# A change to a kernel

A Trainium2 kernel in raw Bass. Each change is traced through the code before it is run; then its result is given, and at the end why.

## The inputs

From the reference program:

~~~python
kernel_name = 'mk_decoder_postln_d1_seqx_r4_f8de18'
~~~

The reference program's inputs, by name, type and shape:

~~~text
x: float32 [8, 256, 256]
ctx_1024: float32 [8, 256, 256]
L0_attn_qkv_w: float32 [256, 768]
L0_attn_c1: float32 []
L0_attn_c2: float32 []
L0_attn_conv1_w: float32 [4, 1, 3]
L0_attn_gn_g: float32 [4]
L0_attn_gn_b: float32 [4]
L0_attn_conv2_w: float32 [1, 4, 3]
L0_attn_conv2_b: float32 [1]
L0_attn_ch_w1: float32 [256, 64]
L0_attn_ch_b1: float32 [64]
L0_attn_ch_w2: float32 [64, 256]
L0_attn_ch_b2: float32 [256]
L0_attn_proj_w: float32 [256, 256]
L0_attn_proj_b: float32 [256]
L0_xattn_Wq: float32 [256, 256]
L0_xattn_Wk: float32 [256, 256]
L0_xattn_Wv: float32 [256, 256]
L0_xattn_Wo: float32 [256, 256]
L0_xattn_W1: float32 [256, 256]
L0_xattn_b1: float32 [256]
L0_xattn_W2: float32 [256, 256]
L0_xattn_b2: float32 [256]
L0_xattn_ln1_g: float32 [256]
L0_xattn_ln1_b: float32 [256]
L0_xattn_ln2_g: float32 [256]
L0_xattn_ln2_b: float32 [256]
L0_ffn_in_proj_w: float32 [768, 256]
L0_ffn_in_proj_b: float32 [768]
L0_ffn_out_proj_w: float32 [256, 256]
L0_ffn_out_proj_b: float32 [256]
L0_ffn_ln1_g: float32 [256]
L0_ffn_ln1_b: float32 [256]
L0_ffn_ln2_g: float32 [256]
L0_ffn_ln2_b: float32 [256]
L0_ffn_w_group: float32 [256, 4]
L0_ffn_b_group: float32 [4]
L0_ffn_w_expert: float32 [4, 256, 2]
L0_ffn_b_expert: float32 [4, 2]
L0_ffn_w1: float32 [8, 256, 512]
L0_ffn_b1: float32 [8, 512]
L0_ffn_w2: float32 [8, 512, 256]
L0_ffn_b2: float32 [8, 256]
~~~

## The kernel

This version passes the check below. Parts that the changes do not touch are left out, as marked.

~~~python
from contextlib import ExitStack
import concourse.bass as bass
from concourse import mybir
F32 = mybir.dt.float32
F32R = mybir.dt.float32r
I32 = mybir.dt.int32
ALU = mybir.AluOpType
ACT = mybir.ActivationFunctionType
AX = mybir.AxisListType
P = 128
B, S, D = 8, 256, 256
T = S // P
# ... lines 13 to 33 left out
AD = ALU.add
SU = ALU.subtract
def build(nc, I, out):
# ... lines 37 to 44 left out
    with outer:
        def sbo(name, shape, dt=F32):
            return outer.enter_context(nc.sbuf_tensor(name, shape, dt))
# ... lines 48 to 54 left out
        bank = [outer.enter_context(nc.psum_tensor(f"bank{i}", [P, 512], F32)) for i in range(4)]
        pW = [outer.enter_context(nc.psum_tensor(f"wide{i}", [P, 1024], F32)) for i in range(2)]
        for wide in pW:
# ... lines 58 to 62 left out
        def sbd(name, shape, dt=F32):
            return dense.enter_context(nc.sbuf_tensor(name, shape, dt))
        dw = sbd("dw", [P, WEIGHTS, C, D])
        ahead = {"cin": [sbd(f"cin{l}", [P, T, D]) for l in range(2)], "x": [sbd(f"x{l}", [P, T, D]) for l in range(2)],
                 "pos": sbd("pos", [P, T, D]), "rows": sbd("rows", [P, 11, D]), "brow": sbd("brow", [P, 12]),
# ... lines 68 to 78 left out
        gate_stage(nc, I, sem, ident, nhalf, stat, xsum, chan, wtok, dw, ahead, pT, pD, pS, vT_d)
        next_stage()
        attention_stage(nc, I, sem, ident, nhalf, chan, wtok, logit, dw, w1, b2, ahead, pT, pD, pW,
                        vT_d, xc_d)
        next_stage()
        dense.close()
        moe_stage(nc, I, sem, ident, nhalf, logit, w1, b2, bank, xc_d, out)
        next_stage()
def halves(t):
    return t[:, :, :].rearrange("p a b -> p (a b)")
def plain(pe, out, left, right, start=True, stop=True):
    n = len(left)
    last = None
    for c in range(n):
        last = pe.matmul(out, left[c], right[c], start=(start and c == 0), stop=(stop and c == n - 1))
    return last
def product(pe, out, left, right, start=True, stop=True):
    n = len(left)
    last = None
    for c in range(n):
        (lh, ll), (rh, rl) = left[c], right[c]
        pe.matmul(out, lh, rh, start=(start and c == 0), stop=False)
        pe.matmul(out, lh, rl, start=False, stop=False)
        last = pe.matmul(out, ll, rh, start=False, stop=(stop and c == n - 1))
    return last
class Chain:
    def __init__(self, eng, semaphore, per=0, i=0, base=0):
        self.eng, self.sem, self.per, self.i, self.base, self.n = eng, semaphore, per, i, base, 0
    def __call__(self, ins):
        self.n += 1
        ins.then_inc(self.sem, 1)
        self.eng.wait_ge(self.sem, self.i * self.per + self.base + self.n)
def gate_stage(nc, I, sem, ident, nhalf, stat, xsum, chan, wtok, dw, ahead, pT, pD, pS, vT_d):
    with ExitStack() as ctx:
        def sb(name, shape, dt=F32):
            return ctx.enter_context(nc.sbuf_tensor("g_" + name, shape, dt))
        w = sb("w", [P, C, 3 * D])
        wh = sb("wh", [P, C, 3 * D], F32R)
        wl = sb("wl", [P, C, 3 * D], F32R)
        x = [sb(f"x{l}", [P, T, D]) for l in range(2)]
        xh = [sb(f"xh{l}", [P, C, S], F32R) for l in range(2)]
        xl = [sb(f"xl{l}", [P, C, S], F32R) for l in range(2)]
        vT = [sb(f"vT{l}", [P, C, S]) for l in range(2)]
        bn = [sb(f"bn{l}", [P, T, 2, 6]) for l in range(2)]
        mom = [sb(f"mom{l}", [P, T, 5]) for l in range(2)]
        dk = [sb(f"dk{l}", [P, T, D]) for l in range(2)]
        tick = sb("tick", [P, 1])
        prod = sb("prod", [P, T, D])
        c12 = sb("c12", [P, 2])
        gw = {n: sb(n, s) for n, s in dict(c1w=[32, 3], c2w=[32, 3], gg=[32, 1], gb=[32, 1], cb=[8, 1],
                                           w1=[P, C, R], b1=[R, 1], w2=[R, D], b2=[P, C]).items()}
        pairm = sb("pairm", [32, 32])
        selb = sb("selb", [32, B])
        selq = sb("selq", [32, B])
        t16 = [sb(f"t{i}", [P, NT]) for i in range(5)]
        arep = sb("arep", [P, T, B, CH4])
        apad = sb("apad", [32, S + 2])
        hpad = sb("hpad", [32, S + 2])
        y32 = [sb(f"y{i}", [32, S]) for i in range(6)]
        bn32, mv32 = sb("bn32", [32, 6]), sb("mv32", [32, 2])
        s32 = [sb(f"s32_{i}", [32, 1]) for i in range(8)]
        a8 = [sb(f"a8_{i}", [B, S]) for i in range(7)]
        c8 = [sb(f"c8_{i}", [B, 1]) for i in range(3)]
        hid = sb("hid", [R, B])
        hid0 = sb("hid0", [R, B])
        ze = [sb(f"ze{i}", [P, C, B]) for i in range(3)]
# ... lines 145 to 151 stand in the diff
        x_sum = sem("g_x_sum")
        qk_mm, qk_st, v_mm, v_sb, v_out = lane("qk_mm"), lane("qk_st"), lane("v_mm"), lane("v_sb"), lane("v_out")
        chd, chd2 = sems("chain_stats chain_gates")
        arep_ok, a_tr, st_ok, gm_mm, dev_ok, gv_mm, var_ok, rstd_ok, y_ok, y_mm = sems(
            "arep_ok a_tr st_ok gm_mm dev_ok gv_mm var_ok rstd_ok y_ok y_mm")
        sg_in, sg_ex, sm_in, sm_ex, wt_ok, wt_tr, hid_mm, hid_ok, ch_mm, ch_in, ch_ex = sems(
            "sg_in sg_ex sm_in sm_ex wt_ok wt_tr hid_mm hid_ok ch_mm ch_in ch_ex")
        pX = pS[2:4]
        STAT_STEPS = 8
        block = ctx.enter_context(nc.Block())
        @block.sync
        def _(sp):
            sp.dma_start(w[:, :, :], I["qkv"].rearrange("(c p) n -> p c n", p=P)).then_inc(w_in, 16)
            with sp.Fori(0, PAIRS) as i:
                for l in range(2):
                    sp.wait_ge(x_tr[l], i + 1)
                    sp.dma_start(x[l][:, :, :], I["x"][bass.ds(2 * i + l, 1), :, :].rearrange(
                        "b (t p) d -> p (b t) d", p=P)).then_inc(x_in[l], 16)
            sp.dma_start(c12[:, :], I["c12"].partition_broadcast(P)).then_inc(small_in, 16)
            for n in ("c1w", "c2w", "gg", "gb", "cb", "b1", "w2", "b2"):
                sp.dma_start(gw[n][:, :], I["g_" + n]).then_inc(small_in, 16)
            sp.dma_start(gw["w1"][:, :, :], I["g_w1"].rearrange("(c p) n -> p c n", p=P)).then_inc(small_in, 16)
            for n in ORDER:
                if n not in (W_O, W_OB):
                    sp.dma_start(dw[:, n, :, :], I["wall"][n].rearrange("(c p) n -> p c n", p=P)).then_inc(dw_in, 16)
                    continue
                for c in range(C):
                    for g in range(2):
                        p0 = 64 * g + 32 * c
                        sp.dma_start(dw[p0:p0 + 32, n, :, :],
                                     I["wall"][n].rearrange("(c k g p) n -> c g p k n", c=C, k=C, g=2)[c, g]
                                     ).then_inc(dw_in, 16)
            for l in range(2):
                sp.dma_start(ahead["cin"][l][:, :, :], I["ctx"][l].rearrange("(t p) d -> p t d", p=P)).then_inc(ahead_in, 16)
                sp.dma_start(ahead["x"][l][:, :, :], I["x"][l].rearrange("(t p) d -> p t d", p=P)).then_inc(ahead_in, 16)
            sp.dma_start(ahead["pos"][:, :, :], I["pe"].rearrange("(t p) d -> p t d", p=P)).then_inc(ahead_in, 16)
            sp.dma_start(ahead["rows"][:, :, :], I["rows"][0:11].rearrange("r d -> (r d)").partition_broadcast(P)
                         ).then_inc(ahead_in, 16)
            sp.dma_start(ahead["bfeat"][:, :, :], I["bfeat"]).then_inc(ahead_in, 16)
            sp.dma_start(chunk[:, :], I["chunk"]).then_inc(chunk_in, 16)
            sp.dma_start(ahead["part"][:, :], I["part"]).then_inc(ahead_in, 16)
            sp.dma_start(ahead["brow"][:, :], I["br"].partition_broadcast(P)).then_inc(ahead_in, 16)
            sp.dma_start(ahead["wr"][:, :, :], I["wr"].rearrange("(c p) n -> p c n", p=P)).then_inc(ahead_in, 16)
            sp.wait_ge(ahead_in, 16 * 10)
            sp.wait_ge(dw_in, 16 * DW_LOADS)
        SMALL = 16 * 10
        @block.gpsimd
        def _(pool):
            pool.memset(nhalf[:, :], -0.5).then_inc(mask0, 1)
            pool.memset(ident[:, :], 0.0).then_inc(mask0, 1)
            pool.memset(pairm[:, :], 0.5).then_inc(mask0, 1)
            pool.memset(selb[:, :], 1.0).then_inc(mask0, 1)
            pool.memset(selq[:, :], 0.25).then_inc(mask0, 1)
            pool.wait_ge(mask0, 5)
            pool.affine_select(out=ident[:, :], in_=ident[:, :], compare_op=ALU.not_equal, fill=1.0, base=0,
                               pattern=[[-1, P]], channel_multiplier=1).then_inc(masks, 1)
            pm = pairm[:, :].rearrange("p (g c) -> p g c", c=2)
            pool.affine_select(out=pm, in_=pm, compare_op=ALU.is_ge, fill=0.0, base=0,
                               pattern=[[-2, 16], [0, 2]], channel_multiplier=1).then_inc(masks, 1)
            for m in (selb, selq):
                pool.affine_select(out=m[:, :], in_=m[:, :], compare_op=ALU.is_ge, fill=0.0, base=0,
                                   pattern=[[-CH4, B]], channel_multiplier=1).then_inc(masks, 1)
            pool.wait_ge(masks, 4)
            pool.affine_select(out=pm, in_=pm, compare_op=ALU.is_ge, fill=0.0, base=1,
                               pattern=[[2, 16], [0, 2]], channel_multiplier=-1).then_inc(masks, 1)
# ... lines 217 to 222 stand in the diff
        def _(pe):
            for l in range(2):
                pe.sem_inc(x_tr[l], 1)
                pe.sem_inc(v_mm[l], 1)
            pe.wait_ge(masks, 7)
            pe.wait_ge(w_hi, 1)
            pe.wait_ge(w_lo, 1)
            def turn(i, l):
                pe.wait_ge(x_in[l], 16 * (i + 1))
                pe.wait_ge(x_lo[l], i + 1)
                for c in range(C):
                    for t in range(T):
                        last = pe.transpose(pX[l][:, c * S + t * P:c * S + (t + 1) * P],
                                            x[l][:, t, c * P:(c + 1) * P], ident[:, :])
                last.then_inc(x_tr[l], 1)
            def products(i, l):
                pe.wait_ge(x_hi[l], i + 1)
                pe.wait_ge(x_lo[l], i + 2)
                pe.wait_ge(qk_st[l], i + 1)
                for t in range(T):
                    last = product(pe, (pD[l], pT[l])[t][:, :],
                                   [(xh[l][:, c, t * P:(t + 1) * P], xl[l][:, c, t * P:(t + 1) * P])
                                    for c in range(C)],
                                   [(wh[:, c, 0:2 * D], wl[:, c, 0:2 * D]) for c in range(C)])
                last.then_inc(qk_mm[l], 1)
                pe.wait_ge(v_sb[l], i + 1)
                for m in range(C):
                    cols = slice(2 * D + m * P, 2 * D + (m + 1) * P)
                    last = product(pe, pS[l][:, m * S:(m + 1) * S],
                                   [(wh[:, c, cols], wl[:, c, cols]) for c in range(C)],
                                   [(xh[l][:, c, :], xl[l][:, c, :]) for c in range(C)])
                last.then_inc(v_mm[l], 1)
            for l in range(2):
                turn(0, l)
            with pe.Fori(0, PAIRS - 1) as i:
                for l in range(2):
                    products(i, l)
                    turn(i + 1, l)
            for l in range(2):
                products(PAIRS - 1, l)
            pe.wait_ge(small_in, SMALL)
            pe.wait_ge(x_lo[1], PAIRS + 1)
            pe.wait_ge(x_sum, 2 * PAIRS)
            for c in range(C):
                last = pe.matmul(pS[2][0:R, 0:B], gw["w1"][:, c, :], xsum[:, c, :], start=(c == 0), stop=(c == C - 1))
            last.then_inc(hid_mm, 1)
            pe.wait_ge(hid_ok, 1)
            for c in range(C):
                last = pe.matmul(pS[3][:, c * B:(c + 1) * B], gw["w2"][:, c * P:(c + 1) * P], hid[:, :],
                                 start=True, stop=True)
            last.then_inc(ch_mm, 1)
            pe.wait_ge(arep_ok, 1)
            for t in range(T):
                last = pe.transpose(pT[0][0:32, t * P:(t + 1) * P],
                                    arep[:, t, :, :].rearrange("p b c -> p (b c)"), ident[:, :])
            last.then_inc(a_tr, 1)
            pe.wait_ge(st_ok, 1)
            pe.matmul(pD[0][0:32, 0:1], pairm[:, :], mv32[:, 0:1], start=True, stop=True).then_inc(gm_mm, 1)
            pe.wait_ge(dev_ok, 1)
            pe.matmul(pD[1][0:32, 0:1], pairm[:, :], s32[1][:, :], start=True, stop=True).then_inc(gv_mm, 1)
# ... lines 283 to 290 left out
        def _(act):
            for l in range(2):
                act.sem_inc(v_sb[l], 1)
                act.sem_inc(v_out[l], 1)
# ... lines 295 to 324 left out
        def _(dve):
            for l in range(2):
                dve.sem_inc(qk_st[l], 1)
                dve.sem_inc(x_lo[l], 1)
# ... lines 329 to 441 left out
            dve.wait_ge(chunk_in, 16)
            dve.tensor_copy(ahead["chunk_r"][:, :], chunk[:, :])
R_PROJ, R_B2, R_BV, R_BO, R_XG1, R_XB1, R_XG2, R_XB2, R_FG1, R_FB1, R_FB2, R_FG2 = range(12)
# ... lines 445 to 490 left out
    def at(self, i, k):
        return (i * self.n + (k + 1)) * self.unit + 1
def opened(eng, *lanes):
    for lane in lanes:
        for e in lane:
            eng.sem_inc(e.s, 1)
def attention_stage(nc, I, sem, ident, nhalf, chan, wtok, logit, dw, w1, b2, ahead, pT, pD, pW,
                    vT_d, xc_d):
    with ExitStack() as ctx:
        def sb(name, shape, dt=F32):
            return ctx.enter_context(nc.sbuf_tensor("a_" + name, shape, dt))
        def both(name, shape, dt=F32):
            return [sb(f"{name}{l}", shape, dt) for l in range(2)]
        cin, x, pos, rows, brow, bfeat, chunk_r, part, wr = (
            ahead[n] for n in "cin x pos rows brow bfeat chunk_r part wr".split())
# ... lines 506 to 526 left out
        cin_in, x_in, vT_in = lane("cin_in", 1, 16), lane("x_in", 1, 16), lane("vT_in", 1, 16)
# ... lines 528 to 530 left out
        cin_ok, xb_ok, q_ok, x1b_ok, x2b_ok, x4b_ok, x4f_ok = lanes("cin_ok xb_ok q_ok x1b_ok x2b_ok x4b_ok x4f_ok", 1)
# ... lines 532 to 585 left out
        def _(sp):
            opened(sp, cin_in, x_in, vT_in, x4_w, x5_w, *q_r, *k_r, *max_r)
            def load_cin(i, l):
                sp.dma_start(cin[l][:, :, :], I["ctx"][2 * i + l:2 * i + l + 1, :, :].rearrange(
                    "b (t p) d -> p (b t) d", p=P)).then_inc(cin_in[l].s, 16)
            def load_x(i, l):
                sp.dma_start(x[l][:, :, :], I["x"][2 * i + l:2 * i + l + 1, :, :].rearrange(
                    "b (t p) d -> p (b t) d", p=P)).then_inc(x_in[l].s, 16)
# ... lines 594 to 596 left out
            def stack(i, l, a, x_, hi, lo0, lo, r, tile, hi_rows, lo_row):
                sp.wait_ge(cx_tr[l].s, cx_tr[l].at(i, a - 1))
                sp.wait_ge(hi[l].s, hi[l].at(i, a))
                for row in hi_rows:
                    sp.dma_start(tile[l][third(0, row), :, :].bitcast(F32),
# ... lines 602 to 629 left out
                pass
            def first(i, l, n):
                if n == 5:
                    stack_k(i, l, 0)
                elif n == 14:
                    stack_q(i, l, 0)
            def middle(i, l, n):
                if n == 4 and goes_on(i):
                    sp.wait_ge(tr_cin[l].s, tr_cin[l].at(i, 0))
                    load_cin(i + 1, l)
                    sp.wait_ge(p_rd[l].s, p_rd[l].at(i, 0))
                    load_x(i + 1, l)
                    sp.wait_ge(hi_v[l].s, hi_v[l].at(i, 0))
                    load_v(i + 1, l)
                elif n == 20:
                    stack_k(i, l, 1)
                elif n == 23:
                    stack_q(i, l, 1)
                elif n == 26:
                    sp.wait_ge(x4f_ok[l].s, x4f_ok[l].at(i, 0))
                    sp.dma_start(xc_d[(2 * i + l) * S:(2 * i + l + 1) * S, D:ROW].rearrange("(t p) d -> p t d", p=P),
                                 x1[l][:, :, :]).then_inc(x4_w[l].s, 16)
            def last(i, l, n):
                if n == 5:
                    sp.wait_ge(ln1[l].s, ln1[l].at(i, 1))
                    sp.dma_start(xc_d[(2 * i + l) * S:(2 * i + l + 1) * S, 0:D].rearrange("(t p) d -> p t d", p=P),
                                 x2[l][:, :, :]).then_inc(x5_w[l].s, 16)
            for l in range(2):
                sp.sem_inc(cin_in[l].s, 16)
                sp.sem_inc(x_in[l].s, 16)
                load_v(0, l)
            opened(sp, tr_cin, tr_q, tr_x4, mm_p, mm_w1, mm_w2, mm_r, tr_ao, tr_x2, mm_o, mm_k, mm_v, mm_q, cx_tr, mx_tr)
            for e in (s1, s2, av):
                sp.sem_inc(e.s, 1)
            walk(sp, AT_SP, attention, own, tail, first, middle, last)
            sp.wait_ge(w1_in, 32 * E)
            for l in range(2):
                sp.wait_ge(x4_w[l].s, x4_w[l].at(PAIRS, -1))
                sp.wait_ge(x5_w[l].s, x5_w[l].at(PAIRS, -1))
        @block.gpsimd
        def _(pool):
            opened(pool, cin_ok, xb_ok, rs_ok, q_ok, x1b_ok, x2b_ok, x4b_ok, x4f_ok)
            ones = Chain(pool, ones_ok)
            def set_ones(l):
                for r0 in (32, 96):
                    ones(pool.memset(K[l][r0:r0 + 32, :, :].bitcast(F32), 1.0))
                ones(pool.memset(va[l][:, :, :, :], 1.0))
            def row(r):
                return rows[:, r, :].unsqueeze(1).to_broadcast([P, T, D])
            def full(t):
                return t[:, :, :]
            def power(i, l, k):
                pool.wait_ge(var_ok[l].s, var_ok[l].at(i, k))
                pool.tensor_tensor(rstd[l][:, :], var[l][:, :], nhalf[:, 0:T], ALU.pow).then_inc(rs_ok[l].s, 1)
            def attention(i, l, a, beside):
                for p in range(END + 1):
                    beside(p)
            def own(i, l, a, n):
                pass
            def tail(i, l, a, n):
# ... lines 690 to 702 stand in the diff
                    pool.wait_ge(ln_x1[l].s, ln_x1[l].at(i, 0))
                    pool.wait_ge(mm_o[l].s, mm_o[l].at(i, -1))
                    pool.tensor_tensor(full(q[l]), full(x1[l]), full(pos), AD).then_inc(q_ok[l].s, 1)
                    pool.wait_ge(tr_x4[l].s, tr_x4[l].at(i, -1))
                    pool.tensor_tensor(full(x4[l]), full(x1[l]), row(R_XB2), AD).then_inc(x1b_ok[l].s, 1)
            def middle(i, l, n):
                if n == 4:
                    power(i, l, 1)
                elif n == 5:
                    pool.wait_ge(ln1[l].s, ln1[l].at(i, 0))
                    pool.tensor_tensor(full(q[l]), full(x2[l]), row(R_B2), AD).then_inc(x2b_ok[l].s, 1)
                elif n == 13:
                    power(i, l, 2)
                elif n == 14:
                    power(i, l, 3)
                elif n == 15:
                    pool.wait_ge(ln3[l].s, ln3[l].at(i, 0))
                    pool.tensor_tensor(full(q[l]), full(x4[l]), row(R_BO), AD).then_inc(x4b_ok[l].s, 1)
                    pool.tensor_tensor(full(x1[l]), full(x4[l]), row(R_FB2), AD).then_inc(x4f_ok[l].s, 1)
            def last(i, l, n):
                if n == 4:
                    power(i, l, 4)
            walk(pool, AT_POOL, attention, own, tail, first, middle, last)
        @block.tensor
        def _(pe):
            def turn(l, src, done):
                for c in range(C):
                    for t in range(T):
                        last = pe.transpose(pT[l][:, c * S + t * P:c * S + (t + 1) * P],
                                            src[l][:, t, c * P:(c + 1) * P], ident[:, :])
                last.then_inc(done[l].s, 1)
            def warm(bank, n):
                for _ in range(n):
                    pe.matmul(bank[:, 0:S], ident[:, :], dw[:, W_K, 0, :], start=True, stop=True)
            def residual(l, bank):
                pe.matmul(bank[:, :], ident[:, :], halves(q[l]), start=True, stop=False)
            def by_token(l, src, w, bank, t, start=True):
                return plain(pe, bank[:, t * D:(t + 1) * D], [src[l][:, c, tok(t)] for c in range(C)],
                             [dw[:, w, c, :] for c in range(C)], start, start or t == T - 1)
            def bias(n, bank):
                pe.matmul(bank[:, :], bsplit[:, n, :], chunk_r[:, :], start=True, stop=False)
            def by_feature(l, w, bank, m, start=True):
                return plain(pe, bank[:, m * S:(m + 1) * S], [dw[:, w, c, tok(m)] for c in range(C)],
                             [th[l][:, c, :] for c in range(C)], start, start or m == C - 1)
            def values(i, l, a, g):
                pe.wait_ge(ex.s, ex.at(i, number(l, a) + 2 * g + 1))
                bank = (pT, pD)[g % 2][l]
                if g >= 2:
                    pe.wait_ge(cu_ok[l].s, cu_ok[l].at(i, a * QUADS + g - 2))
                elif g == 0:
                    pe.wait_ge(mx_lo[l].s, mx_lo[l].at(i, 2 * a + HALVES - 1))
                    if a == 0:
                        pe.wait_ge(v_sb[l].s, v_sb[l].at(i, 0))
                    else:
                        pe.wait_ge(va_b[l].s, va_b[l].at(i, 0))
                elif a == 0:
                    pe.wait_ge(q_lo[l].s, q_lo[l].at(i, 0))
                else:
                    pe.wait_ge(va_b[l].s, va_b[l].at(i, 0))
                for kt in range(T):
                    for h in range(4):
                        last = pe.matmul(bank[32 * h:32 * h + 32, 0:S], va[l][:, kt, HC * (h // 2) + 2 * g + h % 2, :],
                                         Ex[g % 2][:, kt, h, :], start=(kt == 0), stop=(kt == T - 1))
                last.then_inc(av.s, 1)
            def scores(r, left, right, rows, l, done):
                jj, t = divmod(r, T)
                for e in range(2):
                    for c in range(C):
                        part_ = slice(64 * c, 64 * c + rows)
                        s = 2 * jj + e
                        last = pe.matmul(pW[r % 2][:, c * 512 + e * S:c * 512 + (e + 1) * S], left[l][part_, s, tok(t)],
                                         right[l][part_, s, :], start=True, stop=True)
                last.then_inc(done.s, 1)
            def attention(i, l, a, beside):
                if i == 0 and a == 0 and l == 0:
# ... lines 778 to 784 stand in the diff
                for r in range(ROUNDS):
                    n = number(l, a) + r
                    if r < 2:
                        pe.wait_ge(ex.s, ex.at(i, max(n - 2, -1)))
                    else:
                        pe.wait_ge(mx.s, mx.at(i, n - 2))
                    scores(r, Q, K, QK_ROWS, l, s1)
                    beside(1 + r)
                for r in range(ROUNDS):
                    n = number(l, a) + r
                    if r % (ROUNDS // HALVES) == 0:
                        h = r // (ROUNDS // HALVES)
                        pe.wait_ge(max_r[h][l].s, max_r[h][l].at(i, a))
                    if r < 2:
                        pe.wait_ge(mx.s, mx.at(i, n + ROUNDS - 2))
                    else:
                        pe.wait_ge(ex.s, ex.at(i, n - 2))
                    scores(r, K, Q, QKM_ROWS, l, s2)
                    beside(1 + SWAP + r)
            def own(i, l, a, n):
                if n < HALVES:
                    turn_maxima(i, l, a, n)
                else:
                    values(i, l, a, n - HALVES)
            def turn_maxima(i, l, a, h):
                pe.wait_ge(mx.s, mx.at(i, number(l, a) + (h + 1) * (ROUNDS // HALVES) - 1))
                if h > 0:
                    pe.wait_ge(mx_lo[l].s, mx_lo[l].at(i, 2 * a + h - 1))
                elif a == 0:
                    pe.wait_ge(hi_q[l].s, hi_q[l].at(i, 0))
                else:
                    pe.wait_ge(q_lo[l].s, q_lo[l].at(i, 1))
                for t in range(T):
                    last = pe.transpose(pT[l][0:HC, h * S + t * P:h * S + (t + 1) * P],
                                        nmax[l][:, t, h * HC:(h + 1) * HC], ident[:, :])
                last.then_inc(mx_tr[l].s, 1)
            def tail(i, l, a, n):
                if n == 0:
                    values(i, l, a, QUADS - 1)
                elif n == 2:
                    pe.wait_ge(cu_ok[l].s, cu_ok[l].at(i, (a + 1) * QUADS - 1))
                    for t in range(T):
                        bank = (pT, pD)[t][l]
                        for g in range(QUADS):
                            last = pe.transpose(bank[:, g * P:(g + 1) * P], cu[:, g, tok(t)], ident[:, :])
                    last.then_inc(cx_tr[l].s, 1)
            def first(i, l, n):
                if n == 0:
                    if i == 0 and l == 0:
                        warm(pW[1], 4)
                    pe.wait_ge(cin_ok[l].s, cin_ok[l].at(i, 0))
                    pe.wait_ge(hi_ao[l].s, hi_ao[l].at(i, -1))
                    turn(l, cin, tr_cin)
                elif n == 2:
                    pe.wait_ge(hi_cin[l].s, hi_cin[l].at(i, 0))
                    pe.wait_ge(cen_o[l].s, cen_o[l].at(i, -1))
                    by_feature(l, W_K, pD[l], 0)
                elif n == 3:
                    by_feature(l, W_K, pD[l], 1).then_inc(mm_k[l].s, 1)
                elif n == 4:
                    by_token(l, th, W_V, pT[l], 0)
# ... lines 846 to 853 left out
                elif n == 10:
                    if i == 0 and l == 0:
                        warm(pW[1], 8)
# ... lines 857 to 867 left out
            def middle(i, l, n):
                if n == 0:
                    warm(pW[0], 2)
# ... lines 871 to 878 left out
                elif n == 6:
                    warm(pT[l], (4, 2)[l])
# ... lines 881 to 915 left out
            def last(i, l, n):
                if n == 0:
                    warm(pW[0], 2)
# ... lines 919 to 927 left out
                elif n == 6:
                    if i == PAIRS - 1 and l == 1:
                        warm(pT[l], 5)
# ... lines 931 to 944 left out
        def _(act):
            opened(act, hi_cin, hi_v, v_sb, hi_q, hi_x2, hi_r, hi_x4, hi_x5, hi_ao, k_hi, q_hi, mx_hi)
            act.sem_inc(ex.s, 1)
            def turned(l, dst, done):
                act.activation(halves(dst[l]), pT[l][:, :], ACT.Copy).then_inc(done[l].s, 1)
            def heads_hi(i, l, x_, bank, mm, r, a, done, tile, hi_rows):
# ... lines 951 to 957 left out
                for row in hi_rows:
                    act.dma_start(tile[l][third(1, row), :, :].bitcast(F32), stage[l][:, x_, 1, 0, :].bitcast(F32)
                                  ).then_inc(r[1][l].s, 16)
            def attention(i, l, a, beside):
                for p in range(1 + SWAP):
                    beside(p)
                for r in range(ROUNDS):
# ... lines 965 to 969 left out
                    act.activation(Ex[g % 2][:, kt, :, :], pW[r % 2][:, :].rearrange("p (h s) -> p h s", h=4),
# ... lines 971 to 1043 left out
        def _(dve):
            opened(dve, p_rd, ln_x1, cen_w, ln2, ln3, va_b, lg_ok, cen_o, ln1, k_lo0, k_lo, q_lo0, q_lo, cx_ok, var_ok,
                   mx_lo, cu_ok)
            dve.sem_inc(mx.s, 1)
# ... lines 1048 to 1073 left out
            def normed(i, l, bank, gain, done, k):
                moments(i, l, lambda t: bank[l][:, t * D:(t + 1) * D])
                for t in range(T):
                    last = dve.scalar_tensor_tensor(x2[l][:, t, :], bank[l][:, t * D:(t + 1) * D], mv[l][:, t, 0:1],
                                                    rows[:, gain, :], SU, MM)
                last.then_inc(done[l].s, 1)
                dve.wait_ge(done[l].s, done[l].at(i, k))
            def scaled(i, l, k, y, done, bias=None, out=None):
                dve.wait_ge(rs_ok[l].s, rs_ok[l].at(i, k))
                for t in range(T):
# ... lines 1084 to 1086 left out
                    elif bias is not None:
                        last = dve.scalar_tensor_tensor(y[l][:, t, :], y[l][:, t, :], rstd[l][:, t:t + 1],
                                                        rows[:, bias, :], MM, AD)
# ... lines 1090 to 1093 left out
            def attention(i, l, a, beside):
                beside(0)
                for r in range(ROUNDS):
                    jj, t = divmod(r, T)
                    dve.wait_ge(s1.s, s1.at(i, number(l, a) + r))
                    dve.tensor_reduce(nmax[l][:, t, :].rearrange("p (h c q e) -> p h q c e", h=HALVES, c=C, q=2)[
                                          :, jj // 2, jj % 2, :, :],
                                      pW[r % 2][:, :].rearrange("p (c e s) -> p c e s", c=C, e=2),
# ... lines 1102 to 1117 left out
            def tail(i, l, a, n):
                if n == 1:
                    context(i, l, a, QUADS - 1)
                elif n == 3:
# ... lines 1122 to 1126 left out
                    for t in range(T):
                        bank = (pT, pD)[t][l][:, :].rearrange("p (h e) -> p h e", h=H)
                        last = dve.tensor_tensor(ao[l][:, t, :].rearrange("p (h d) -> p h d", h=H),
                                                 bank[:, :, 0:HD],
                                                 rsum[l][:, t, :].unsqueeze(2).to_broadcast([P, H, HD]), MM)
                    last.then_inc(cx_ok[l].s, 1)
            def first(i, l, n):
                if n == 3:
                    heads_lo(i, l, 1, pD, k_hi, 0, k_lo0, k_lo)
                elif n == 8:
                    dve.wait_ge(mm_p[l].s, mm_p[l].at(i, 0))
                    dve.wait_ge(xb_ok[l].s, xb_ok[l].at(i, 0))
# ... lines 1139 to 1149 left out
            def middle(i, l, n):
# ... lines 1151 to 1159 left out
                elif n == 14:
                    dve.wait_ge(x1b_ok[l].s, x1b_ok[l].at(i, 0))
# ... lines 1162 to 1170 left out
                elif n == 26:
                    dve.wait_ge(mm_v[l].s, mm_v[l].at(i, 1))
                    dve.tensor_tensor(va[l][:, :, :, 0:HD],
                                      pD[l][:, :].rearrange("p (t h d) -> p t h d", t=T, h=H),
                                      rows[:, R_BV, :].rearrange("p (h d) -> p h d", h=H).unsqueeze(1
                                          ).to_broadcast([P, T, H, HD]), AD).then_inc(va_b[l].s, 1)
            def last(i, l, n):
# ... lines 1178 to 1182 left out
                elif n == 9:
                    dve.wait_ge(mm_r[l].s, mm_r[l].at(i, 0))
                    dve.tensor_tensor(logit[:, (2 * i + l) * T:(2 * i + l + 1) * T, :],
                                      pD[l][:, 0:T * 12].rearrange("p (t n) -> p t n", t=T),
                                      brow[:, :].unsqueeze(1).to_broadcast([P, T, 12]), AD).then_inc(lg_ok[l].s, 1)
# ... lines 1188 to 1190 left out
def moe_stage(nc, I, sem, ident, nhalf, logit, w1, b2, bank, xc_d, out):
    with ExitStack() as ctx:
        def sb(name, shape, dt=F32):
            return ctx.enter_context(nc.sbuf_tensor("m_" + name, shape, dt))
# ... lines 1195 to 1222 left out
        after, token = sb("after", [P, 1]), sb("token", [P, NT])
# ... lines 1224 to 1234 left out
        w_in, b_in, c_in, m0, masks, cst_in = (one(n) for n in "w_in b_in c_in m0 masks cst_in".split())
# ... lines 1236 to 1243 left out
        pX, pH, pHT, pY = bank[0:2], bank[2:4], bank[4:6], bank[6:8]
        def there(c):
            return 0 <= c < TILES
        def done(eng, semaphore, c):
            if c >= 0:
                eng.wait_ge(semaphore, c + 1)
        def expert(eng, c):
            return eng.value_load(texp_i[0:1, c:c + 1], min_val=0, max_val=E - 1)
        block = ctx.enter_context(nc.Block())
        @block.sync
        def _(sp):
            sp.dma_start(cst[:, :], I["cst"].partition_broadcast(P)).then_inc(cst_in, 16)
            sp.dma_start(b1[:, :, :], I["b1"].partition_broadcast(P)).then_inc(b_in, 16)
            sp.dma_start(w2[:, :, :, :], I["w2"].rearrange("e (c p) f -> p e c f", p=P)).then_inc(w_in, 16)
            for l in range(OB):
                sp.wait_ge(out_w[l], 16 * ((TILES + OB - 1 - l) // OB))
        @block.gpsimd
        def _(pool):
            pool.memset(low[:, :], 1.0).then_inc(m0, 1)
            pool.memset(ones[:, :], 1.0).then_inc(m0, 1)
            pool.wait_ge(m0, 2)
            pool.affine_select(out=low[:, :], in_=low[:, :], compare_op=ALU.is_ge, fill=0.0, base=-1,
                               pattern=[[1, P]], channel_multiplier=-1).then_inc(masks, 1)
            def gather(c):
                done(pool, u_ok, c - XB)
                pool.indirect_dma_start(out=xs[c % XB][:, :], out_offset=None, in_=xc_d,
                                        in_offset=bass.IndirectOffsetOnAxis(ap=ids[:, c:c + 1], axis=0)
                                        ).then_inc(xs_in[c % XB], 16)
            pool.wait_ge(id_ok, 1)
            for c in range(AHEAD):
                gather(c)
            flat_out = out.rearrange("b s d -> (b s) d")
            for c in range(TILES + 4):
                if there(c + AHEAD):
                    gather(c + AHEAD)
                if there(c):
                    done(pool, var1_ok, c)
                    pool.tensor_tensor(rstd1[c % 2][:, :], var1[c % 2][:, :], nhalf[:, 0:1], ALU.pow).then_inc(rs1_ok, 1)
                if there(c - 1):
                    done(pool, var2_ok, c - 1)
                    done(pool, o_ok, c - 1 - UB)
                    pool.tensor_tensor(rstd2[(c - 1) % UB][:, :], var2[(c - 1) % UB][:, :], nhalf[:, 0:1], ALU.pow
                                       ).then_inc(rs2_ok, 1)
                if there(c - 3):
                    if c == 3:
                        pool.wait_ge(oid_ok, 1)
                    done(pool, o_ok, c - 3)
                    pool.indirect_dma_start(out=flat_out, out_offset=bass.IndirectOffsetOnAxis(
                                                ap=oids[:, c - 3:c - 2], axis=0),
                                            in_=o[(c - 3) % OB][:, :], in_offset=None, bounds_check=B * S - 1,
                                            oob_is_err=False).then_inc(out_w[(c - 3) % OB], 16)
        @block.tensor
        def _(pe):
            def warm(n):
                for _ in range(n):
                    pe.matmul(bank[1][:, 0:F], ident[:, :], w1[:, 0, 0, :], start=True, stop=True)
            pe.wait_ge(m0, 2)
            pe.wait_ge(masks, 1)
            pe.matmul(bank[5][:, 0:P], ones[:, :], low[:, :], start=True, stop=True).then_inc(line_mm, 1)
            warm(3)
            pe.wait_ge(oh_ok, 1)
# ... lines 1305 to 1311 stand in the diff
                    pe.wait_ge(place_ok, n // 4 + 1)
                last = pe.matmul(bank[0][:, 0:3 * TILES], place[:, n, :], want[:, n, :, :].rearrange("p k c -> p (k c)"),
                                 start=(n == 0), stop=(n == NT - 1))
            last.then_inc(id_mm, 1)
            warm(3)
            pe.wait_ge(tab_ok, 1)
            pe.wait_ge(oid_ok, 1)
            for c in range(-2, TILES + 1):
                if there(c + 2):
                    l = c % 2
                    pe.wait_ge(xs_in[(c + 2) % XB], 16 * ((c + 2) // XB + 1))
                    done(pe, xT_ok, c)
                    for k in range(C):
                        last = pe.transpose(pX[l][:, k * P:(k + 1) * P], xs[(c + 2) % XB][:, k * P:(k + 1) * P], ident[:, :])
                    last.then_inc(x_tr, 1)
                if there(c + 1):
                    l = (c + 1) % 2
                    e = expert(pe, c + 1)
                    done(pe, hb_ok, c - 1)
                    done(pe, xT_ok, c + 1)
                    plain(pe, pH[l][:, :], [xT[l][:, k, :] for k in range(C)],
                          [w1[:, bass.ds(e, 1), k, :].rearrange("p o f -> p (o f)") for k in range(C)]
                          ).then_inc(h_mm, 1)
                if there(c - 1):
                    l = (c - 1) % 2
                    e = expert(pe, c - 1)
                    done(pe, y_ok, c - 3)
                    done(pe, hT_ok, c - 1)
                    if c == 1:
                        pe.wait_ge(w_in, 16)
                    plain(pe, pY[l][:, 0:D], [hT[l][:, k, :] for k in range(FC)],
                          [w2[:, bass.ds(e, 1), k, :].rearrange("p o f -> p (o f)") for k in range(FC)]
                          ).then_inc(y_mm, 1)
                if there(c):
                    l = c % 2
                    done(pe, hb_ok, c)
                    done(pe, hT_ok, c - 2)
                    for k in range(FC):
                        last = pe.transpose(pHT[l][:, k * P:(k + 1) * P], hb[l][:, k * P:(k + 1) * P], ident[:, :])
                    last.then_inc(h_tr, 1)
        @block.scalar
        def _(act):
            act.dma_start(gain[:, :], I["rows"][R_FG2].partition_broadcast(P)).then_inc(c_in, 16)
            act.wait_ge(g_in, 1)
            act.activation(gx[:, :, :], gl[:, :, :], ACT.Exp).then_inc(g_ex, 1)
            act.wait_ge(e_in, 1)
            act.activation(ee[:, :, :, :], el[:, :, :, :], ACT.Exp).then_inc(e_ex, 1)
            for c in range(-2, TILES + 4):
                if there(c + 2):
                    l = c % 2
                    done(act, x_tr, c + 2)
                    done(act, h_mm, c)
                    act.activation(halves(xT[l]), pX[l][:, 0:D], ACT.Copy).then_inc(xT_ok, 1)
                if there(c):
                    l = c % 2
                    done(act, h_tr, c)
                    done(act, y_mm, c - 2)
                    act.activation(halves(hT[l]), pHT[l][:, :], ACT.Relu).then_inc(hT_ok, 1)
                if there(c - 3):
                    k = c - 3
                    done(act, mr_ok, k)
# ... lines 1373 to 1377 left out
        def _(dve):
# ... lines 1379 to 1384 left out
            dve.tensor_tensor(gl[:, :, :], lg, r16[0][:, :].unsqueeze(2).to_broadcast([P, NT, G]), SU).then_inc(g_in, 1)
            step(dve.tensor_reduce(em[:, :, :], le, AX.X, ALU.max))
            dve.tensor_tensor(el[:, :, :, :], le, em[:, :, :].unsqueeze(3).to_broadcast([P, NT, G, EPG]), SU
# ... lines 1388 to 1391 left out
            step(dve.tensor_tensor(gp[:, :, :], gx[:, :, :], r16[2][:, :].unsqueeze(2).to_broadcast([P, NT, G]), MM))
            step(dve.tensor_reduce(r16[3][:, :], gp[:, :, :], AX.X, ALU.max))
            step(dve.tensor_tensor(raw[:, :, :], gp[:, :, :], r16[3][:, :].unsqueeze(2).to_broadcast([P, NT, G]),
# ... lines 1395 to 1405 left out
            step(dve.tensor_tensor(ep[:, :, :, :], ee[:, :, :, :],
                                   em[:, :, :].unsqueeze(3).to_broadcast([P, NT, G, EPG]), MM))
            step(dve.tensor_tensor(pick[:, :, :, :], ep[:, :, :, :],
                                   ohg[:, :, :].unsqueeze(3).to_broadcast([P, NT, G, EPG]), MM))
# ... lines 1410 to 1414 left out
            dve.tensor_tensor(oh[:, :, :].rearrange("p n (g e) -> p n g e", g=G),
                              ohg[:, :, :].unsqueeze(3).to_broadcast([P, NT, G, EPG]),
                              ohe[:, :, :].unsqueeze(2).to_broadcast([P, NT, G, EPG]), MM).then_inc(oh_ok, 1)
            dve.wait_ge(masks, 1)
# ... lines 1419 to 1436 left out
            step(dve.tensor_tensor(cmp_n[:, :, :], total[:, NT - 1, :].unsqueeze(2).to_broadcast([P, E, NT]),
                                   cst[:, 0:NT].unsqueeze(1).to_broadcast([P, E, NT]), ALU.is_gt))
# ... lines 1439 to 1449 left out
            step(dve.tensor_tensor(rank[:, :, :], start[:, :].unsqueeze(1).to_broadcast([P, NT, E]), rank[:, :, :], SU))
# ... lines 1451 to 1454 left out
            step(dve.tensor_tensor(over, r16[1][:, :].unsqueeze(2).to_broadcast([P, NT, TILES]),
                                   cst[:, NT:].unsqueeze(1).to_broadcast([P, NT, TILES]), ALU.is_ge))
# ... lines 1457 to 1460 left out
            for k, what in enumerate((token, gate)):
                dve.tensor_tensor(want[:, :, k, :], want[:, :, 2, :], what[:, :].unsqueeze(2).to_broadcast([P, NT, TILES]), MM
                                  ).then_inc(want_ok, 1)
            for n in range(0, NT, 4):
                dve.tensor_tensor(place[:, n:n + 4, :], line[:, :].unsqueeze(1).to_broadcast([P, 4, P]),
                                  r16[4][:, n:n + 4].unsqueeze(2).to_broadcast([P, 4, P]), ALU.is_equal).then_inc(place_ok, 1)
            step(dve.tensor_tensor(cmp_t[:, :, :], cst[:, NT:].unsqueeze(2).to_broadcast([P, TILES, E]),
                                   ends[:, :].unsqueeze(1).to_broadcast([P, TILES, E]), ALU.is_ge))
# ... lines 1469 to 1546 left out
def layouts(inputs):
# ... lines 1548 to 1575 left out
    a["rows"] = np.stack([g["L0_attn_proj_b"], x_("b2"), bi[2 * D:], f_("out_proj_b"), x_("ln1_g"), x_("ln1_b"),
# ... lines 1577 to 1579 left out
    pos = np.arange(S, dtype=np.float32)[:, None]
    div = np.exp(np.arange(0, D, 2, dtype=np.float32) * np.float32(-np.log(10000.0) / D))
    pe = np.zeros((S, D), np.float32)
    pe[:, 0::2] = np.sin(pos * div)
    pe[:, 1::2] = np.cos(pos * div)
# ... lines 1585 to 1590 left out
    arrays, I = {}, {}
    for name, a in layouts(inputs).items():
        arrays[f"in_{name}_dram"] = a
        I[name] = nc.dram_tensor(f"in_{name}_dram", a.shape, mybir.dt.from_np(a.dtype), kind="ExternalInput").ap()
# ... lines 1595 to 1598 left out
~~~

## The check

Each version is built for the chip and then run in the instruction-level simulator with its race detector on. The run must end, and the outputs must be finite and agree with the reference within bounds. A version can fail by a data race, a semaphore race, a deadlock, NaN or inf, wrong values, a read of memory that it has not written, or a refusal by the build. The simulator fills memory that was never written with NaN and refuses most reads of bytes that still belong to an earlier tile. The race detector takes semaphore waits and drains, with what follows from them, as order. Queue order serves between TensorE's matmuls and transposes, except in the row-tile case below; on another engine it does not order a compute instruction's write after an earlier compute instruction's read, whatever the distance. It also counts as data races, when nothing orders them, two engines on one PSUM bank and 32-partition quadrant, reads included; two matmuls from different row tiles of one tiling mode into one bank and quadrant; and two Pool instructions in which different Q7 cores both read or both write the same 16 partitions, the cores being counted from each operand's start partition. A wait on an engine's compute instruction covers its earlier compute instructions. Most reads of SBUF or PSUM bytes last written under another tensor's name are refused, padding included.

## Change 1, to the kernel above

~~~diff
--- before.py
+++ after.py
@@ -145,7 +145,7 @@
         def sems(names):
             return (sem("g_" + n) for n in names.split())
         w_in, small_in, w_hi, w_lo, mask0, masks = sems("w_in small_in w_hi w_lo mask0 masks")
-        dw_in, ahead_in, chunk_in = sems("dw_in ahead_in chunk_in")
+        dw_in, ahead_in, chunk_in, summed = sems("dw_in ahead_in chunk_in summed")
         chunk = ctx.enter_context(nc.sbuf_tensor("g_chunk", [2 * C, C * S], F32))
         lane = lambda n: [sem(f"g_{n}{l}") for l in range(2)]
         x_in, x_tr, x_hi, x_lo = lane("x_in"), lane("x_tr"), lane("x_hi"), lane("x_lo")
@@ -217,6 +217,15 @@
             for m in (selb, selq):
                 pool.affine_select(out=m[:, :], in_=m[:, :], compare_op=ALU.is_ge, fill=0.0, base=CH4 - 1,
                                    pattern=[[CH4, B]], channel_multiplier=-1).then_inc(masks, 1)
+            pool.wait_ge(masks, 7)
+            pool.wait_ge(ahead_in, 16 * 10)
+            for l in range(2):
+                pool.tensor_tensor(ahead["cin"][l][:, :, :], ahead["cin"][l][:, :, :], ahead["pos"][:, :, :], AD
+                                   ).then_inc(summed, 1)
+                pool.tensor_tensor(ahead["x"][l][:, :, :], ahead["x"][l][:, :, :],
+                                   ahead["rows"][:, R_PROJ, :].unsqueeze(1).to_broadcast([P, T, D]), AD
+                                   ).then_inc(summed, 1)
+            pool.wait_ge(summed, 4)
             pool.wait_ge(var_ok, 1)
             pool.tensor_tensor(s32[3][:, :], s32[2][:, :], nhalf[0:32, 0:1], ALU.pow).then_inc(rstd_ok, 1)
         @block.tensor
@@ -690,13 +699,17 @@
                 pass
             def first(i, l, n):
                 if n == 0:
-                    pool.wait_ge(cin_in[l].s, cin_in[l].at(i, 0))
-                    pool.tensor_tensor(full(cin[l]), full(cin[l]), full(pos), AD).then_inc(cin_ok[l].s, 1)
-                    pool.wait_ge(x_in[l].s, x_in[l].at(i, 0))
-                    pool.tensor_tensor(full(x[l]), full(x[l]), row(R_PROJ), AD).then_inc(xb_ok[l].s, 1)
                     if i == 0:
-                        pool.wait_ge(xb_ok[l].s, xb_ok[l].at(i, 0))
+                        pool.sem_inc(cin_ok[l].s, 1)
+                        pool.sem_inc(xb_ok[l].s, 1)
+                        if l == 1:
+                            pool.wait_ge(x1b_ok[0].s, x1b_ok[0].at(i, 0))
                         set_ones(l)
+                    else:
+                        pool.wait_ge(cin_in[l].s, cin_in[l].at(i, 0))
+                        pool.tensor_tensor(full(cin[l]), full(cin[l]), full(pos), AD).then_inc(cin_ok[l].s, 1)
+                        pool.wait_ge(x_in[l].s, x_in[l].at(i, 0))
+                        pool.tensor_tensor(full(x[l]), full(x[l]), row(R_PROJ), AD).then_inc(xb_ok[l].s, 1)
                 elif n == 8:
                     power(i, l, 0)
                 elif n == 9:
@@ -778,7 +791,7 @@
                     pe.wait_ge(bias_ok, 4)
                 beside(0)
                 pe.wait_ge(ex.s, ex.at(i, max(number(l, a) - 2, -1)))
-                warm(pW[0], 8 if i == 0 and a == 0 and l == 0 else 1)
+                warm(pW[0], 15 if i == 0 and a == 0 and l == 0 else 1)
                 for c in range(C):
                     pe.wait_ge(k_r[c][l].s, k_r[c][l].at(i, a))
                     pe.wait_ge(q_r[c][l].s, q_r[c][l].at(i, a))
@@ -1305,7 +1318,7 @@
             flat = oh[:, :, :].rearrange("p n e -> p (n e)")
             pe.matmul(bank[6][:, 0:NT * E], low[:, :], flat, start=True, stop=True)
             pe.matmul(bank[7][:, 0:NT * E], ones[:, :], flat, start=True, stop=True).then_inc(cnt_mm, 1)
-            warm(8)
+            warm(11)
             pe.wait_ge(want_ok, 3)
             for n in range(NT):
                 if n % 4 == 0:
~~~

### Trace

1. Hunks, in order.
 - Gate semaphores: `summed` joins the unpacking.
 - Gate Pool block: waits `masks` 7 and `ahead_in` 160, then four in-place `tensor_tensor` adds on `ahead["cin"][l]` and `ahead["x"][l]`, reading `pos` and `rows`. Each increments `summed`; wait 4.
 - Attention Pool `first`, n == 0: for i == 0 the adds become `sem_inc`s on `cin_ok[l]` and `xb_ok[l]`. The wait before `set_ones` becomes nothing for l = 0 and `x1b_ok[0]` for l = 1.
 - Attention PE: 15 warm matmuls into `pW[0]` instead of 8.
 - MoE PE: `warm(11)` into `bank[1]` instead of 8.

2. Names and unpacking. `"dw_in ahead_in chunk_in summed"` splits into four for four targets. `AD` stands above `build`. `R_PROJ` is bound at module level after `gate_stage`, yet it is looked up when the function runs, after the module has loaded, and it equals 0. The added semaphore is one of the 256 on the core, of which some are reserved. The full total cannot be formed from the printed lines.

3. Does `ahead_in` reach 160, and only when all loads landed? Increments of 16: cin and x for two lanes (4), pos, rows, bfeat, part, brow, wr (6). That is 10 loads, 160 in all, the whole sum, so no partial completion satisfies it. `chunk` counts on `chunk_in`. `masks`: one on ident, one on pairm, two in the first loop, one in the second pairm select, two in the last loop, so 7.

4. Can the Pool wait lock the gate stage? SP issues these loads after its `Fori`, which needs `x_tr`. PE gives `x_tr` once masks reach 7, and all mask selects precede the new wait. PE then needs products of ACT and DVE, and of Pool only `masks` and, at the tail, `rstd_ok`. SP's dw and ahead loads contain no wait on `rstd_ok`. The old next Pool wait, `var_ok` 1, lies behind `gv_mm` at the end of PE's stream. The new adds only delay `rstd_ok`, which no load needs. The printed lines show no cycle.

5. Legality and bytes of the adds. All operands are fp32 in SBUF: `[P, T, D]` twice, and a `[P, 1, D]` row broadcast over T, the same form as `row(R_PROJ)` in attention. Pool touches no PSUM. Every operand was written by an SP DMA counted in `ahead_in`, under the same tensor, and `rows[0:11]` contains row 0. In-place adds stay with each core's own partitions. The four outputs are distinct tensors. Neighbours before them are selects on other tensors with start partition 0; the neighbour after is `s32[3]`, also starting at 0, so no Q7 core meets another's partitions. The printed DVE gate code writes `chunk_r` in `ahead`, which these adds do not touch. Its middle lines are left out.

6. Is the sum finished before attention reads it? `pool.wait_ge(summed, 4)` needs all four adds, four increments of one. The Pool program reaches the end of the Block only after that, and `next_stage()` lies before attention. So PE's `turn(l, cin, tr_cin)` and DVE's use of x see finished data. The values are cin + pos and x + row 0, exactly those of the removed adds, once each: for i = 0 the attention branch does not add again.

7. Semaphore values for `cin_ok`. `at(i, k) = (i*n + k + 1)*unit + 1` with n = unit = 1 gives 2 at i = 0, 3 at i = 1, 5 at i = 3. `opened(pool, cin_ok, xb_ok, ...)` gives 1 and the new `sem_inc` gives 2. At i = 1 the add increments to 3. Can that 3 satisfy somebody's wait for 2 out of order? The add waits for `cin_in` = 33 (1 + 16 from SP's `sem_inc` + 16 from the real load). SP issues that load after `tr_cin` at (0,0), which PE gives after its wait for `cin_ok` 2. For x, the load waits on `p_rd` (0,0), and DVE's n == 8 waits `xb_ok` first. Each increment is thus ordered behind the previous wait.
   `cin_in` and `x_in` at (0,0) now have no Pool waiter, but their count of 33 still requires both increments: SP's initial 1 and 16 precede its DMA in program order.

8. Lane 0's `set_ones(0)` lost its wait. What did it guard? `pool.memset(K[l][r0:r0+32...])` starts at partition 32 or 96, so its Q7 cores, counted from the start, differ from those of a 128-partition write. Formerly the two adds ran immediately before. Now only `sem_inc`s precede it in this stage. The earlier full writes lie before `next_stage()`, and `summed` 4 was waited on. The wait's reason left with the adds. Between the memsets `Chain` waits on each increment: 1, 2, 3.

9. Lane 1. Pool instructions between lane 0's `set_ones(0)` and `first(0, 1, 0)` would be lane 0's power(0,0,0), the `q` add and the `x4` add, all from partition 0. The last increments `x1b_ok[0]` to 2, and `at(0, 0)` = 2. A wait on an engine's compute instruction covers its earlier compute instructions, so the memset of K[1] at partition 32 is ordered behind all of them. The chain values continue at 4, 5, 6 on `ones_ok`, so its waiters' constants keep their meaning.

10. Could that wait be a self-deadlock? It is met by Pool's own n == 9 of `first(0, 0)`. If Pool walked `first(0, 1, 0)` earlier than that, it would stop for ever. `walk` and `AT_POOL` are left out. The printed signs: each `attention(i, l, a, beside)` calls pieces of other work beside it. PE's `first` holds Q and K production for lane 0 and SP's n == 14 is `stack_q(i, l, 0)`, all needed by attention (0, a = 0). Warm-ups at n == 0 and n == 10 are restricted to i == 0, l == 0, which fits a lane 0 prologue with nothing beside it. So lane 1's `first` seems to run beside lane 0's attention, after lane 0's n == 9. The n == 9 add itself needs `ln_x1[0]`, `mm_o` at -1 and `tr_x4` at -1 (both opened at 1), none of which comes from lane 1's ones. Under that order the wait adds no cycle. This remains the one dependency resting on unseen order.

11. Does the earlier `cin_ok`/`xb_ok` expose any missing order? SP's reload of cin waits `tr_cin`, and that of x waits `p_rd`. The i > 0 branch keeps its old order of adds. Consumers of `va` and K after the memsets were not ordered by the old `xb_ok`, since `set_ones` came after it; their wait is in left-out lines and is not altered.

12. Warm matmuls. The 15 into `pW[0]` follow `ex.at(i, max(number - 2, -1))`, as the 8 did, and precede `scores(0)`, which overwrites with `start=True`. They read ident and `dw[W_K]`, loaded in the gate. The MoE's three added ones go into `bank[1]`, right behind eight identical ones, while `pX[1]` is first transposed into later on the same PE. TensorE queue order serves there, at the full-row tile.

13. Weighing. No certain fault appears. The riskiest new access is the lane 1 memset of K at partition 32 following full-width Pool writes, closed by `pool.wait_ge(x1b_ok[0].s, ...)`. Its only danger is the unseen walk order, which would give a hang. For the moved sums, `pool.wait_ge(summed, 4)` closes the order. The forecast is a pass, with deadlock as the leading alternative.

Verdict before the run: it passes the check (chance of passing: 85 in 100).

### Result

The version passed the check.

## Why change 1 passed

A near version failed with a data race:

~~~text
RaceCondition: Serialization hazard (Pool instruction with Q7 core 2 writing SBUF partitions 32-47 then Pool instruction with Q7 core 0 writing SBUF partitions 32-47): the earlier instruction is Pool instruction #28 and engine Pool is only synchronized with Pool instructions through #26 when the current instruction issues; two Q7 cores both reading, or both writing, the same 16 SBUF partitions at the same time can corrupt data and hang the Pool engine (seen on trn2 hardware). Make the Pool engine wait for the earlier instruction's completion before it issues the current one.
Earlier instruction:
[cut]
~~~

From that version to this one:

~~~diff
--- before.py
+++ after.py
@@ -703,4 +703,6 @@
                         pool.sem_inc(cin_ok[l].s, 1)
                         pool.sem_inc(xb_ok[l].s, 1)
+                        if l == 1:
+                            pool.wait_ge(x1b_ok[0].s, x1b_ok[0].at(i, 0))
                         set_ones(l)
                     else:
~~~

The weak spot is `set_ones`. Its `pool.memset(K[l][r0:r0 + 32, :, :].bitcast(F32), 1.0)` starts at partition 32 or 96, so core 0 writes partitions that core 2 or 6 writes in an instruction starting at partition 0. The kernel before the change waited on `xb_ok[l]` here. The change moves the first-trip adds into the gate stage, and that wait goes with them.

For l == 1, Pool has by then issued lane 0's n == 9 work, whose last printed add writes all of `x4[0]` and increments `x1b_ok[0]`. `pool.wait_ge(x1b_ok[0].s, x1b_ok[0].at(i, 0))` asks for 2, the opening 1 plus that increment. The wait also covers the earlier Pool instructions.

The near version differs only in lacking those two lines. Its message has core 2 writing partitions 32-47 in #28, then core 0 writing the same partitions, with Pool synchronized only through #26. The cut message names no code pair; likely it is the `x4` add and the first memset of `K[1]`.

The deciding rule, from the message, is that such a pair needs a wait for completion. The GPSIMD page agrees that consecutive Pool instructions are no barrier between cores. Lane 0 needs no such wait: in the gate `pool.wait_ge(summed, 4)` covers the four adds, and the near version, equally without one for lane 0, was reported only at #28.

On a chip. No chip run of this version is shown, and a pass in the simulator leaves that open.

The trace in hindsight. The forecast was right. Step 9 decided it: the full-width Pool adds of lane 0 come before the lane 1 memset at partition 32, and `x1b_ok[0]` at 2 covers them. Recounted: `ahead_in` 10 loads, 160; `masks` 7; `cin_ok` 2, then 3 at i = 1; `cin_in` 33 at i = 1; `ones_ok` 4, 5, 6 for lane 1.

Step 10 inferred the order of `walk` and `AT_POOL`, which are left out. The pass settles that the wait does not lock Pool, and the near message fits that order. Steps 6 and 8 leaned on `next_stage()`, whose body is not printed. Step 11 left the consumers of K and `va` to left-out lines; the simulator reported nothing there.

To carry over: when moving Pool work removes a completion wait before a Pool instruction that starts at partition 32 or 96, find which start-0 Pool instructions now precede it and check that a remaining wait or drain covers the last of them, for each lane separately.
